# A change to a kernel

A Trainium2 kernel in Tile for eight cores. Each change is traced through the code before it is run; then its result is given, and at the end why.

## The inputs

From the reference program:

~~~python
kernel_name = 'mk_decoder_preln_d1_seqx_r4_672255'
~~~

The reference program's inputs, by name, type and shape, before any split over the cores:

~~~text
x: bfloat16 [32, 112, 256]
ctx_1024: bfloat16 [32, 375, 256]
L0_attn_W_qkv: bfloat16 [256, 768]
L0_attn_W_out: bfloat16 [256, 256]
L0_xattn_Wq: bfloat16 [256, 256]
L0_xattn_Wkv: bfloat16 [256, 512]
L0_xattn_Wo: bfloat16 [256, 256]
L0_xattn_rel_bias: bfloat16 [32, 16]
L0_ffn_router_w: bfloat16 [8, 256]
L0_ffn_gate_w: bfloat16 [8, 256, 512]
L0_ffn_gate_b: bfloat16 [8, 512]
L0_ffn_up_w: bfloat16 [8, 256, 512]
L0_ffn_up_b: bfloat16 [8, 512]
L0_ffn_down_w: bfloat16 [8, 512, 256]
L0_ffn_down_b: bfloat16 [8, 256]
~~~

## The kernel

This version passes the check below. Lines that stand in the diff are not repeated here, as marked.

~~~python
import numpy as np
import ml_dtypes
import concourse.bass as bass
from concourse import mybir
BF = mybir.dt.bfloat16
F32 = mybir.dt.float32
AF = mybir.ActivationFunctionType
OP = mybir.AluOpType
AX = mybir.AxisListType
PSUM = bass.MemoryType.PSUM
B, S, D, KC, H = 4, 112, 256, 375, 16
T = B * S
CH = [(0, 128), (128, 128), (256, 119)]
RUNS = [[15, 0], [14, 21], [13, 48], [12, 66], [11, 80], [10, 89], [9, 96], [8, 100], [7, 104], [6, 105], [5, 106],
        [4, 107], [3, 108], [2, 109], [1, 110], [0, 111], [17, 112], [18, 113], [19, 114], [20, 115], [21, 116],
        [22, 117], [23, 118], [24, 119], [25, 123], [26, 127], [27, 134], [28, 143], [29, 157], [30, 175], [31, 202]]
NF = 512
ORDER = [8 * g + 2 * r + p for r in range(4) for g in range(2) for p in range(2)]
def input_shard_spec():
    sh = (("core_a", "core_b", "hbm"), None, None)
    return {"x": sh, "ctx_1024": sh}
def _table(parts):
    off, o = {}, 0
    for n, a in parts.items():
        off[n] = (o, a.shape[1])
        o += a.shape[1]
    return np.concatenate(list(parts.values()), 1).astype(ml_dtypes.bfloat16), off
def _consts():
    c = {}
    c["ident"] = np.eye(128, dtype=np.float32)
    j = np.zeros((128, 112), np.float32)
    j[np.arange(112), 111 - np.arange(112)] = 1
    c["rev"] = j
    pm = np.zeros((128, 512), np.float32)
    col = np.arange(256)
    pm[:, :256] = (col // 16) % 2 == 0
    pm[:, 256:] = (col // 16) % 2 == 1
# ... lines 38 to 44 stand in the diff
        i1 = RUNS[n + 1][1] if n + 1 < len(RUNS) else NF
        oh[bk, i0:i1] = 1
    d["oh"] = oh
    sel = np.zeros((32, 8 * 128), np.float32)
    for e in range(8):
        sel[e, e * 128:(e + 1) * 128] = 1
    d["sel"] = sel
    return _table(c), _table(d)
def kernel(tc, ins, outs):
    nc = tc.nc
    (cb_np, off), (db_np, off2) = _consts()
    cdram = nc.inline_tensor(cb_np, name="cbtab")
    ddram = nc.inline_tensor(db_np, name="dbtab")
    fscr = nc.dram_tensor("fscr", [H, NF], BF)
    x, ctx = ins["x"], ins["ctx_1024"]
    V, A, G, PE = nc.vector, nc.scalar, nc.gpsimd, nc.tensor
    with tc.tile_pool(name="per", bufs=1) as per, tc.tile_pool(name="wk", bufs=2) as wk:
        x_sb = per.tile([S, B, D], BF, name="x_sb")
        nc.sync.dma_start(out=x_sb[:], in_=x.rearrange("b s d -> s b d"))
        relb = per.tile([32, H], BF, name="relb")
        nc.scalar.dma_start(out=relb[:], in_=ins["L0_xattn_rel_bias"][:, :])
        cb2 = per.tile([32, db_np.shape[1]], BF, name="cb2")
        nc.scalar.dma_start(out=cb2[:], in_=ddram[:, :])
        cb = per.tile([128, cb_np.shape[1]], BF, name="cb")
        nc.sync.dma_start(out=cb[:], in_=cdram[:, :])
        wqkv = per.tile([128, 2, 768], BF, name="wqkv")
        nc.scalar.dma_start(out=wqkv[:], in_=ins["L0_attn_W_qkv"].rearrange("(k p) n -> p k n", p=128))
        A.preload_act_table_set("natural_log_exp_and_others")
        ctx_sb = per.tile([128, 12, D], BF, name="ctx_sb")
        cf = ctx.rearrange("b k d -> (b k) d")
        nc.sync.dma_start(out=ctx_sb[:, 0:4, :], in_=cf[0:512, :].rearrange("(c p) d -> p c d", p=128))
        wkv = per.tile([128, 2, 512], BF, name="wkv")
        nc.sync.dma_start(out=wkv[:], in_=ins["L0_xattn_Wkv"].rearrange("(k p) n -> p k n", p=128))
        w256 = {}
        for n in ["L0_xattn_Wq", "L0_attn_W_out", "L0_xattn_Wo"]:
            w256[n] = per.tile([128, 2, 256], BF, name=n)
            nc.sync.dma_start(out=w256[n][:], in_=ins[n].rearrange("(k p) n -> p k n", p=128))
        nc.sync.dma_start(out=ctx_sb[:, 4:8, :], in_=cf[512:1024, :].rearrange("(c p) d -> p c d", p=128))
        nc.sync.dma_start(out=ctx_sb[:, 8:11, :], in_=cf[1024:1408, :].rearrange("(c p) d -> p c d", p=128))
        nc.sync.dma_start(out=ctx_sb[:92, 11, :], in_=cf[1408:1500, :])
        rw = per.tile([8, D], BF, name="rw")
        nc.sync.dma_start(out=rw[:], in_=ins["L0_ffn_router_w"][:, :])
        gbr = per.tile([64, 128], BF, name="gbr")
        nc.sync.dma_start(out=gbr[:32, :], in_=ins["L0_ffn_gate_b"].rearrange("e (c p) -> (e c) p", p=128))
        nc.sync.dma_start(out=gbr[32:, :], in_=ins["L0_ffn_up_b"].rearrange("e (c p) -> (e c) p", p=128))
        db = per.tile([8, D], BF, name="db")
        nc.sync.dma_start(out=db[:], in_=ins["L0_ffn_down_b"][:, :])
        wg = per.tile([128, 8, 2, 512], BF, name="wg")
        wu = per.tile([128, 8, 2, 512], BF, name="wu")
        wd = per.tile([128, 8, 4, 256], BF, name="wd")
        for e in range(8):
            nc.sync.dma_start(out=wg[:, e], in_=ins["L0_ffn_gate_w"][e].rearrange("(k p) f -> p k f", p=128))
            nc.sync.dma_start(out=wu[:, e], in_=ins["L0_ffn_up_w"][e].rearrange("(k p) f -> p k f", p=128))
            nc.sync.dma_start(out=wd[:, e], in_=ins["L0_ffn_down_w"][e].rearrange("(k p) f -> p k f", p=128))
        def C(n, p=128):
            o, w = off[n]
            return cb[:p, o:o + w]
        def C2(n, p=32):
            o, w = off2[n]
            return cb2[:p, o:o + w]
        ident, rev, cm0 = C("ident"), C("rev", 112), C("cmask", S)
        eps = per.tile([128, 1], F32, name="eps")
        V.memset(eps[:], 1e-5)
        identf = per.tile([112, 112], F32, name="identf")
        va = per.tile([S, B, H, 17], BF, name="va")
        vx = per.tile([128, B, 3, H, 17], BF, name="vx")
        ctxT = per.tile([128, 2, 1536], BF, name="ctxT")
        kxT = per.tile([128, 2, 1536], BF, name="kxT")
# ... lines 113 to 119 stand in the diff
        pcount = [0]
        EBm = per.tile([128, 3, H, S], BF, name="EBm")
        x2 = per.tile([S, B, D], F32, name="x2")
        x3 = per.tile([S, B, D], F32, name="x3")
        wqm = per.tile([128, 2, 2, 256], BF, name="wqm")
        wxm = per.tile([128, 2, 2, 256], BF, name="wxm")
        q2 = per.tile([128, 2, B, 2, S], BF, name="q2")
        kT = per.tile([128, 2, T], BF, name="kT")
        xnT = per.tile([128, 2, T], BF, name="xnT")
        xn3T = per.tile([128, 2, T], BF, name="xn3T")
        rwT = per.tile([128, 2, 8], F32, name="rwT")
        gub = per.tile([128, 64], F32, name="gub")
# ... lines 132 to 190 stand in the diff
                    i = 4 * i4 + j
                    n = 128 if i < 11 else 92
# ... lines 193 to 283 stand in the diff
                m8 = wk.tile([S, 8], F32, name="m8")
# ... lines 285 to 368 stand in the diff
                    cc.remote_dma_broadcast_einops(every[:], y_sb[:].rearrange("p b d -> p (b d)"), remote_sem=recv, repeat="R p f -> S p R f")
                    cc.wait_inc(recv, 16, acquire=[every[:]])
                if nb == 2:
                    for r in range(8):
# ... lines 373 to 376 stand in the diff
~~~

## The check

Each version is built for the chip and then run in the instruction-level simulator with its race detector on. The run must end, and the outputs must be finite and agree with the reference within bounds. A version can fail by a data race, a semaphore race, a deadlock, NaN or inf, wrong values, a read of memory that it has not written, or a refusal by the build. The simulator fills memory that was never written with NaN and refuses most reads of bytes that still belong to an earlier tile. Tile gives a tile its slot at its first write; tiles of one tag take their slots in the order in which the code first writes them, while other ready work may be reordered; a deadlock over slots is found when the kernel is built. The race detector takes semaphore waits and drains, with what follows from them, as order. Queue order serves between TensorE's matmuls and transposes, except in the row-tile case below; on another engine it does not order a compute instruction's write after an earlier compute instruction's read, whatever the distance. It also counts as data races, when nothing orders them, two engines on one PSUM bank and 32-partition quadrant, reads included; two matmuls from different row tiles of one tiling mode into one bank and quadrant; and two Pool instructions in which different Q7 cores both read or both write the same 16 partitions, the cores being counted from each operand's start partition. A wait on an engine's compute instruction covers its earlier compute instructions. Most reads of SBUF or PSUM bytes last written under another tensor's name are refused, padding included.

## Change 1, to the kernel above

~~~diff
--- before.py
+++ after.py
@@ -38,7 +38,7 @@
     c["pm"] = pm
     k = np.arange(128)[:, None]
     q = np.arange(112)[None, :]
-    c["cmask"] = ((k <= q) & (k > q - 64)).astype(np.float32)
+    c["cmask"] = np.tile(np.where((k <= q) & (k > q - 64), 0.0, -1e30), (1, 4)).astype(np.float32)
     d = {}
     oh = np.zeros((32, NF), np.float32)
     for n, (bk, i0) in enumerate(RUNS):
@@ -113,7 +113,7 @@
         G.memset(va[:, :, :, 16:17], 1.0)
         G.memset(vx[:, :, :, :, 16:17], 1.0)
         G.memset(ctxT[:, :, 1500:], 0.0)
-        NP = 5
+        NP = 6
         Pbuf = [per.tile([128, H * S + 16], BF, name=f"P{i}") for i in range(NP)]
         for p in Pbuf:
             G.memset(p[:, H * S:], 0.0)
@@ -131,60 +131,76 @@
         gub = per.tile([128, 64], F32, name="gub")
         gates = per.tile([S, B, 8], F32, name="gates")
         gT = per.tile([8, T + 16], BF, name="gT")
-        G.memset(gT[:, T:], 0.0)
-        for par in range(2):
-            for wm, src in ((wqm, wqkv[:, :, 0:256]),):
-                G.tensor_tensor(out=wm[:, par], in0=src, in1=C("pm")[:, 256 * par:256 * par + 256].unsqueeze(1).to_broadcast([128, 2, 256]), op=OP.mult)
-        def lnorm(src, dst, tagp, eng):
-            st = wk.tile([S, 6], F32, name="st" + tagp)
-            mv = wk.tile([S, 2], F32, name="mv" + tagp)
-            rs = wk.tile([S, 1], F32, name="rs" + tagp)
-            V.bn_stats(out=st[:], in_=src)
-            V.bn_aggr(out=mv[:], in_=st[:])
-            A.activation(out=rs[:], in_=mv[:, 1:2], func=AF.Ln, bias=eps[:S, :], scale=1.0)
-            A.activation(out=rs[:], in_=rs[:], func=AF.Exp, scale=-0.5)
-            eng.tensor_scalar(out=dst, in0=src, scalar1=mv[:, 0:1], scalar2=rs[:, 0:1], op0=OP.subtract, op1=OP.mult)
+        G.memset(gT[:], 0.0)
+        def newton_rsqrt(dst, var, tag, n):
+            vv = wk.tile([S, n], F32, name="nv" + tag)
+            t1 = wk.tile([S, n], F32, name="nt" + tag)
+            I32 = mybir.dt.int32
+            V.tensor_scalar(out=vv[:], in0=var, scalar1=1e-5, scalar2=None, op0=OP.add)
+            V.tensor_scalar(out=t1[:].bitcast(I32), in0=vv[:].bitcast(I32), scalar1=1, scalar2=None, op0=OP.logical_shift_right)
+            V.tensor_scalar(out=dst.bitcast(I32), in0=t1[:].bitcast(I32), scalar1=-1, scalar2=0x5F3759DF, op0=OP.mult, op1=OP.add)
+            for _ in range(3):
+                V.tensor_tensor(out=t1[:], in0=dst, in1=dst, op=OP.mult)
+                V.scalar_tensor_tensor(out=t1[:], in0=t1[:], scalar=-0.5, in1=vv[:], op0=OP.mult, op1=OP.mult)
+                V.scalar_tensor_tensor(out=dst, in0=t1[:], scalar=1.5, in1=dst, op0=OP.add, op1=OP.mult)
+        E = mybir.EngineType
         with tc.tile_pool(name="pS", bufs=2, space=PSUM) as pS, tc.tile_pool(name="pM", bufs=2, space=PSUM) as pM, \
-                tc.tile_pool(name="pO", bufs=2, space=PSUM) as pO:
+                tc.tile_pool(name="pO", bufs=2, space=PSUM) as pO, \
+                tc.manual_schedule(engines={E.PE, E.Activation, E.DVE}):
             def misc(shape, dt):
                 return pM.tile(shape, dt, name="misc")
-            ft = misc([H, NF], F32)
+            evi = [0]
+            def evac(out, in_, eng=None):
+                if eng is None:
+                    eng = "AV"[evi[0] % 2]
+                    evi[0] += 1
+                (A.copy if eng == "A" else V.tensor_copy)(out=out, in_=in_)
+            st1 = per.tile([S, B, 6], F32, name="st1")
+            mv1 = per.tile([S, B, 2], F32, name="mv1")
+            rs1 = per.tile([S, B], F32, name="rs1")
+            for b in range(B):
+                V.bn_stats(out=st1[:, b], in_=x_sb[:, b])
+            for b in range(B):
+                V.bn_aggr(out=mv1[:, b], in_=st1[:, b])
+            A.activation(out=rs1[:], in_=mv1[:, :, 1], func=AF.Ln, bias=eps[:S, :], scale=1.0)
+            A.activation(out=rs1[:], in_=rs1[:], func=AF.Exp, scale=-0.5)
             relp = per.tile([32, 4, 2, 2], BF, name="relp")
             V.tensor_copy(out=relp[:], in_=relb[:].rearrange("b (g r p) -> b r g p", g=2, r=4, p=2))
-            PE.matmul(ft[:], lhsT=relp[:].rearrange("b r g p -> b (r g p)"), rhs=C2("oh"), start=True, stop=True)
-            fsb = per.tile([H, NF], BF, name="fsb")
-            A.activation(out=fsb[:], in_=ft[:], func=AF.Exp)
-            G.dma_start(out=fscr[:, :], in_=fsb[:])
-            for c, (o, n) in enumerate(CH):
-                G.dma_start(out=EBm[:n, c], in_=bass.AP(tensor=fscr, offset=o, ap=[[1, n], [NF, H], [1, S]]))
-            def transp(src, dst, perm):
-                tp = misc([128, 2, S], BF)
-                for k in range(2):
-                    PE.transpose(tp[:, k, :], src[:, 128 * k:128 * k + 128], perm)
-                V.tensor_copy(out=dst, in_=tp[:])
-            for b in range(B):
-                xn = wk.tile([S, D], BF, name="xn")
-                lnorm(x_sb[:, b], xn[:], "1", V)
-                transp(xn, xnT[:, :, b * S:(b + 1) * S], ident[:S, :S])
-            for g in range(2):
-                for par in range(2):
-                    ps = misc([128, 512], F32)
+            for par in range(2):
+                V.tensor_tensor(out=wqm[:, par], in0=wqkv[:, :, 0:256],
+                                in1=C("pm")[:, 256 * par:256 * par + 256].unsqueeze(1).to_broadcast([128, 2, 256]), op=OP.mult)
+                G.tensor_tensor(out=wxm[:, par], in0=w256["L0_xattn_Wq"][:],
+                                in1=C("pm")[:, 256 * par:256 * par + 256].unsqueeze(1).to_broadcast([128, 2, 256]), op=OP.mult)
+            for bb in range(2):
+                tp = misc([128, 2, 2, S], BF)
+                for i in range(2):
+                    b = 2 * bb + i
+                    xn = wk.tile([S, D], BF, name="xn")
+                    V.tensor_scalar(out=xn[:], in0=x_sb[:, b], scalar1=mv1[:, b, 0:1], scalar2=rs1[:, b:b + 1], op0=OP.subtract, op1=OP.mult)
                     for k in range(2):
-                        PE.matmul(ps[:, :T], lhsT=wqm[:, par, k, 128 * g:128 * g + 128], rhs=xnT[:, k, :], start=k == 0, stop=k == 1)
-                    (A.copy if par else V.tensor_copy)(out=q2[:, g, :, par, :], in_=ps[:, :T].rearrange("p (b s) -> p b s", b=B))
+                        PE.transpose(tp[:, k, i, :], xn[:, 128 * k:128 * k + 128], ident[:S, :S])
+                evac(xnT[:, :, 2 * bb * S:2 * (bb + 1) * S], tp[:].rearrange("p k i s -> p k (i s)"))
+            def qkv_q(g, par):
                 ps = misc([128, 512], F32)
                 for k in range(2):
+                    PE.matmul(ps[:, :T], lhsT=wqm[:, par, k, 128 * g:128 * g + 128], rhs=xnT[:, k, :], start=k == 0, stop=k == 1)
+                evac(q2[:, g, :, par, :], ps[:, :T].rearrange("p (b s) -> p b s", b=B))
+            def qkv_k(g):
+                ps = misc([128, 512], F32)
+                for k in range(2):
                     PE.matmul(ps[:, :T], lhsT=wqkv[:, k, 256 + 128 * g:384 + 128 * g], rhs=xnT[:, k, :], start=k == 0, stop=k == 1)
-                (A.copy if g else V.tensor_copy)(out=kT[:, g, :], in_=ps[:, :T])
-            for bb in range(2):
+                evac(kT[:, g, :], ps[:, :T])
+            def qkv_v(bb):
                 ps = misc([S, 2, D], F32)
                 for i in range(2):
                     b = 2 * bb + i
                     for k in range(2):
                         PE.matmul(ps[:, i], lhsT=xnT[:, k, b * S:(b + 1) * S], rhs=wqkv[:, k, 512:], start=k == 0, stop=k == 1)
-                (A.copy if bb else V.tensor_copy)(out=va[:, 2 * bb:2 * bb + 2, :, 0:16], in_=ps[:].rearrange("p i (h d) -> p i h d", h=H))
-            for par in range(2):
-                G.tensor_tensor(out=wxm[:, par], in0=w256["L0_xattn_Wq"][:], in1=C("pm")[:, 256 * par:256 * par + 256].unsqueeze(1).to_broadcast([128, 2, 256]), op=OP.mult)
+                evac(va[:, 2 * bb:2 * bb + 2, :, 0:16], ps[:].rearrange("p i (h d) -> p i h d", h=H))
+            for g in range(2):
+                for par in range(2):
+                    qkv_q(g, par)
+                qkv_k(g)
             def ctx_tr(i4):
                 tp = misc([128, 2, 4, 128], BF)
                 for j in range(4):
@@ -193,91 +209,123 @@
                     for k in range(2):
                         PE.transpose(tp[:, k, j, :n], ctx_sb[:n, i, 128 * k:128 * k + 128], ident[:n, :n])
                 w = 512 if i4 < 2 else 476
-                A.copy(out=ctxT[:, :, 512 * i4:512 * i4 + w], in_=tp[:].rearrange("p k j s -> p k (j s)")[:, :, :w])
-            def ctx_k(i):
+                evac(ctxT[:, :, 512 * i4:512 * i4 + w], tp[:].rearrange("p k j s -> p k (j s)")[:, :, :w], "V")
+            def ctx_k(i, g):
                 o = 512 * i
-                n = 512
-                for g in range(2):
-                    ps = misc([128, 512], F32)
+                ps = misc([128, 512], F32)
+                for k in range(2):
+                    PE.matmul(ps[:], lhsT=wkv[:, k, 128 * g:128 * g + 128], rhs=ctxT[:, k, o:o + 512], start=k == 0, stop=k == 1)
+                evac(kxT[:, g, o:o + 512], ps[:], "A")
+            vxf = vx[:].rearrange("p b c h d -> p (b c) h d")
+            def ctx_v(j):
+                ps = misc([128, 2, D], F32)
+                for ii in range(2):
+                    b, c = divmod(2 * j + ii, 3)
+                    o = b * KC + CH[c][0]
                     for k in range(2):
-                        PE.matmul(ps[:, :n], lhsT=wkv[:, k, 128 * g:128 * g + 128], rhs=ctxT[:, k, o:o + n], start=k == 0, stop=k == 1)
-                    (A.copy if g else V.tensor_copy)(out=kxT[:, g, o:o + n], in_=ps[:, :n])
-            def ctx_v(b):
-                for cs in ((0, 1), (2,)):
-                    ps = misc([128, 2, D], F32)
-                    for ii, c in enumerate(cs):
-                        o = CH[c][0]
-                        for k in range(2):
-                            PE.matmul(ps[:, ii], lhsT=ctxT[:, k, b * KC + o:b * KC + o + 128], rhs=wkv[:, k, 256:], start=k == 0, stop=k == 1)
-                    A.copy(out=vx[:, b, cs[0]:cs[-1] + 1, :, 0:16], in_=ps[:, :len(cs)].rearrange("p i (h d) -> p i h d", h=H))
-            def attend(chunks, scale, mul, On):
-                O = pO.tile([128, H, 17], F32, name="O")
-                nch = len(chunks)
-                for ci, (n, kt, qmk, vv) in enumerate(chunks):
-                    P = Pbuf[pcount[0] % NP]
-                    pcount[0] += 1
-                    for t in range(2):
-                        Sp = pS.tile([128, 2, 512], F32, name="Sp")
-                        for g in range(2):
-                            for rr in range(2):
-                                r = 2 * t + rr
-                                PE.matmul(Sp[:n, rr, 224 * g:224 * g + 224], lhsT=kt(g, r), rhs=qmk(g, r), start=True, stop=True)
-                        A.activation(out=P[:n, t * 896:(t + 1) * 896].rearrange("p (a c) -> p a c", a=2),
-                                     in_=Sp[:n, :, :448], func=AF.Exp, scale=scale)
-                    m, eng = mul(ci, n)
-                    eng.tensor_tensor(out=P[:n, :H * S].rearrange("p (h s) -> p h s", h=H),
-                                      in0=P[:n, :H * S].rearrange("p (h s) -> p h s", h=H), in1=m, op=OP.mult)
-                    for pos in range(H):
-                        h = ORDER[pos]
-                        PE.matmul(O[:, h, :], lhsT=P[:n, pos * S:pos * S + 128], rhs=vv(h), start=ci == 0 and pos == 0,
-                                  stop=ci == nch - 1, skip_group_check=True)
+                        PE.matmul(ps[:, ii], lhsT=ctxT[:, k, o:o + 128], rhs=wkv[:, k, 256:], start=k == 0, stop=k == 1)
+                evac(vxf[:, 2 * j:2 * j + 2, :, 0:16], ps[:].rearrange("p i (h d) -> p i h d", h=H), "A")
+            def ctx_gen():
+                for i in range(3):
+                    ctx_tr(i)
+                    yield
+                    for g in range(2):
+                        ctx_k(i, g)
+                        yield
+                    for j in ((0,), (1, 2), (3, 4, 5))[i]:
+                        ctx_v(j)
+                        yield
+            def bias_gen():
+                ft = misc([H, NF], F32)
+                PE.matmul(ft[:], lhsT=relp[:].rearrange("b r g p -> b (r g p)"), rhs=C2("oh"), start=True, stop=True)
+                fsb = per.tile([H, NF], BF, name="fsb")
+                A.activation(out=fsb[:], in_=ft[:], func=AF.Exp)
+                G.dma_start(out=fscr[:, :], in_=fsb[:])
+                for c, (o, n) in enumerate(CH):
+                    G.dma_start(out=EBm[:n, c], in_=bass.AP(tensor=fscr, offset=o, ap=[[1, n], [NF, H], [1, S]]))
+                yield
+                V.tensor_copy(out=identf[:], in_=ident[:112, :112])
+                tb = misc([128, 2, 8], BF)
+                for k in range(2):
+                    PE.transpose(tb[:, k, :], rw[:, 128 * k:128 * k + 128], ident[:8, :8])
+                V.tensor_copy(out=rwT[:], in_=tb[:])
+                yield
+                tb = misc([128, 64], BF)
+                PE.transpose(tb[:], gbr[:], ident[:64, :64])
+                V.tensor_copy(out=gub[:], in_=tb[:])
+                yield
+            def transp(src, dst, perm, eng):
+                tp = misc([128, 2, S], BF)
+                for k in range(2):
+                    PE.transpose(tp[:, k, :], src[:, 128 * k:128 * k + 128], perm)
+                evac(dst, tp[:], eng)
+            def normalise(O):
+                On = wk.tile([S, D], BF, name="On")
                 rc = wk.tile([S, H], F32, name="rc")
                 V.reciprocal(out=rc[:], in_=O[:S, :, 16])
                 V.tensor_tensor(out=On[:].rearrange("p (h d) -> p h d", h=H), in0=O[:S, :, 0:16],
                                 in1=rc[:].unsqueeze(2).to_broadcast([S, H, 16]), op=OP.mult)
-            def outproj(On, perm, w, res, dst):
-                OT = wk.tile([128, 2, S], BF, name="OT")
-                transp(On, OT[:], perm)
+                return On
+            def outproj(OT, w, res, dst):
                 ps = misc([S, D], F32)
                 for k in range(2):
                     PE.matmul(ps[:], lhsT=OT[:, k, :], rhs=w256[w][:, k, :], start=k == 0, stop=k == 1)
                 V.tensor_tensor(out=dst, in0=ps[:], in1=res, op=OP.add)
-            def selfattn(b):
-                On = wk.tile([S, D], BF, name="On")
-                attend([(S, lambda g, r: kT[32 * r:32 * r + 32, g, b * S:(b + 1) * S],
-                         lambda g, r: q2[32 * r:32 * r + 32, g, b].rearrange("p j s -> p (j s)"),
-                         lambda h: va[:, b, h, :])], 0.25,
-                       lambda ci, n: (cm0.unsqueeze(1).to_broadcast([S, H, S]), G if b else V), On)
-                outproj(On, ident[:S, :S], "L0_attn_W_out", x_sb[:, b], x2[:, b])
-            def xattn(b):
+            def stats(src, tag):
+                st = wk.tile([S, 6], F32, name="st" + tag)
+                mv = wk.tile([S, 2], F32, name="mv" + tag)
+                V.bn_stats(out=st[:], in_=src)
+                V.bn_aggr(out=mv[:], in_=st[:])
+                return mv
+            qxs = {}
+            def chain_S(b, O):
+                On = normalise(O)
+                yield
+                OT = wk.tile([128, 2, S], BF, name="OT")
+                transp(On, OT[:], ident[:S, :S], "V")
+                yield
+                outproj(OT, "L0_attn_W_out", x_sb[:, b], x2[:, b])
+                mv = stats(x2[:, b], "2")
+                rs = wk.tile([S, 1], F32, name="rs2")
+                A.activation(out=rs[:], in_=mv[:, 1:2], func=AF.Ln, bias=eps[:S, :], scale=1.0)
+                A.activation(out=rs[:], in_=rs[:], func=AF.Exp, scale=-0.5)
+                yield
                 xn = wk.tile([S, D], BF, name="xn")
-                lnorm(x2[:, b], xn[:], "2", V)
+                V.tensor_scalar(out=xn[:], in0=x2[:, b], scalar1=mv[:, 0:1], scalar2=rs[:, 0:1], op0=OP.subtract, op1=OP.mult)
+                yield
                 xnT2 = wk.tile([128, 2, S], BF, name="xnT2")
-                transp(xn, xnT2[:], rev)
-                qx = wk.tile([128, 2, 2, S], BF, name="qx")
+                transp(xn, xnT2[:], rev, "V")
+                yield
+                qx = per.tile([128, 2, 2, S], BF, name=f"qx{b}")
                 ps = misc([128, 2, 2, S], F32)
                 for g in range(2):
                     for par in range(2):
                         for k in range(2):
                             PE.matmul(ps[:, g, par], lhsT=wxm[:, par, k, 128 * g:128 * g + 128], rhs=xnT2[:, k, :], start=k == 0, stop=k == 1)
-                V.tensor_copy(out=qx[:], in_=ps[:])
-                On = wk.tile([S, D], BF, name="On")
-                def mk(ci, o, n):
-                    return (n, lambda g, r: kxT[32 * r:32 * r + 32, g, b * KC + o:b * KC + o + n],
-                            lambda g, r: qx[32 * r:32 * r + 32, g].rearrange("p j s -> p (j s)"),
-                            lambda h: vx[:n, b, ci, h, :])
-                attend([mk(ci, o, n) for ci, (o, n) in enumerate(CH)], 1.0,
-                       lambda ci, n: (EBm[:n, ci], V), On)
-                outproj(On, rev, "L0_xattn_Wo", x2[:, b], x3[:, b])
-            def route(b):
+                evac(qx[:], ps[:], "V")
+                qxs[b] = qx
+                yield
+            def chain_X(b, O):
+                On = normalise(O)
+                yield
+                OT = wk.tile([128, 2, S], BF, name="OT")
+                transp(On, OT[:], rev, "V")
+                yield
+                outproj(OT, "L0_xattn_Wo", x2[:, b], x3[:, b])
+                mv = stats(x3[:, b], "3")
+                yield
+                rs = wk.tile([S, 1], F32, name="rs3")
+                newton_rsqrt(rs[:], mv[:, 1:2], "3", 1)
                 xf = wk.tile([S, D], F32, name="xf")
-                lnorm(x3[:, b], xf[:], "3", G)
+                V.tensor_scalar(out=xf[:], in0=x3[:, b], scalar1=mv[:, 0:1], scalar2=rs[:, 0:1], op0=OP.subtract, op1=OP.mult)
+                yield
                 tp = misc([128, 2, S], F32)
                 for k in range(2):
                     PE.transpose(tp[:, k, :], xf[:, 128 * k:128 * k + 128], identf[:])
                 xfT = wk.tile([128, 2, S], F32, name="xfT")
-                V.tensor_copy(out=xfT[:], in_=tp[:])
+                evac(xfT[:], tp[:], "A")
                 G.tensor_copy(out=xn3T[:, :, b * S:(b + 1) * S], in_=xfT[:])
+                yield
                 lg = misc([S, 8], F32)
                 for k in range(2):
                     PE.matmul(lg[:], lhsT=xfT[:, k, :], rhs=rwT[:, k, :], start=k == 0, stop=k == 1)
@@ -285,84 +333,191 @@
                 V.max(out=m8[:], in_=lg[:])
                 lgs = wk.tile([S, 8], F32, name="lgs")
                 V.tensor_scalar(out=lgs[:], in0=lg[:], scalar1=m8[:, 0:1], scalar2=None, op0=OP.subtract)
+                mk = wk.tile([S, 8], F32, name="mk")
+                V.tensor_scalar(out=mk[:], in0=lg[:], scalar1=m8[:, 1:2], scalar2=None, op0=OP.is_ge)
                 ex = wk.tile([S, 8], F32, name="ex")
                 zs = wk.tile([S, 1], F32, name="zs")
-                A.activation(out=ex[:], in_=lgs[:], func=AF.Exp, accum_out=zs[:])
+                if b < 2:
+                    A.activation(out=ex[:], in_=lgs[:], func=AF.Exp, accum_out=zs[:])
+                    yield
+                else:
+                    th = wk.tile([S, 8], F32, name="th")
+                    dn = wk.tile([S, 8], F32, name="dn")
+                    A.activation(out=th[:], in_=lgs[:], func=AF.Tanh, scale=0.5)
+                    yield
+                    V.tensor_scalar(out=dn[:], in0=th[:], scalar1=-1.0, scalar2=1.0, op0=OP.mult, op1=OP.add)
+                    V.reciprocal(out=dn[:], in_=dn[:])
+                    V.scalar_tensor_tensor(out=ex[:], in0=th[:], scalar=1.0, in1=dn[:], op0=OP.add, op1=OP.mult)
+                    V.tensor_reduce(out=zs[:], in_=ex[:], axis=AX.X, op=OP.add)
                 em = wk.tile([S, 8], F32, name="em")
-                V.scalar_tensor_tensor(out=em[:], in0=lg[:], scalar=m8[:, 1:2], in1=ex[:], op0=OP.is_ge, op1=OP.mult)
+                V.tensor_tensor(out=em[:], in0=mk[:], in1=ex[:], op=OP.mult)
                 sm = wk.tile([S, 1], F32, name="sm")
                 V.tensor_reduce(out=sm[:], in_=em[:], axis=AX.X, op=OP.add)
                 V.scalar_tensor_tensor(out=sm[:], in0=zs[:], scalar=1e-9, in1=sm[:], op0=OP.mult, op1=OP.add)
                 V.reciprocal(out=sm[:], in_=sm[:])
                 V.tensor_scalar(out=gates[:, b], in0=em[:], scalar1=sm[:, 0:1], scalar2=None, op0=OP.mult)
+                yield
                 gp = misc([8, S], F32)
                 PE.transpose(gp[:], gates[:, b], identf[:])
                 V.tensor_copy(out=gT[:, b * S:(b + 1) * S], in_=gp[:])
-            def prep():
-                V.tensor_copy(out=identf[:], in_=ident[:112, :112])
-                tb = misc([128, 2, 8], BF)
-                for k in range(2):
-                    PE.transpose(tb[:, k, :], rw[:, 128 * k:128 * k + 128], ident[:8, :8])
-                V.tensor_copy(out=rwT[:], in_=tb[:])
-                tb = misc([128, 64], BF)
-                PE.transpose(tb[:], gbr[:], ident[:64, :64])
-                V.tensor_copy(out=gub[:], in_=tb[:])
-            selfattn(0)
-            ctx_tr(0)
-            ctx_k(0)
-            ctx_v(0)
-            selfattn(1)
-            xattn(0)
-            ctx_tr(1)
-            ctx_k(1)
-            ctx_v(1)
-            selfattn(2)
-            xattn(1)
-            prep()
-            route(0)
-            ctx_tr(2)
-            ctx_k(2)
-            ctx_v(2)
-            selfattn(3)
-            xattn(2)
-            route(1)
-            ctx_v(3)
-            xattn(3)
-            route(2)
-            route(3)
-        with tc.tile_pool(name="pY", bufs=1, space=PSUM) as pY, tc.tile_pool(name="pG", bufs=2, space=PSUM) as pG:
-            o = outs[0].rearrange("(r b) s d -> s r b d", r=8)
-            pbs = per.tile([128, 8, T], BF, name="pbs")
-            for e in range(8):
-                pb = pG.tile([128, 512], F32, name="pb")
-                PE.matmul(pb[:, :T], lhsT=C2("sel", 8)[:, e * 128:(e + 1) * 128], rhs=gT[:, :T], start=True, stop=True)
-                (A.copy if e % 2 else V.tensor_copy)(out=pbs[:, e], in_=pb[:, :T])
-            for (b0, nb) in ((0, 2), (2, 1), (3, 1)):
+                yield
+            units = [("S", b, 0) for b in range(B)] + [("X", b, c) for b in range(B) for c in range(3)]
+            POOLC = 0
+            Ps, Os, Sps = {}, {}, {}
+            def score(hs):
+                kind, b, c = units[hs // 2]
+                t = hs % 2
+                Sp = pS.tile([128, 2, 512], F32, name="Sp")
+                Sps[hs] = Sp
+                n = S if kind == "S" else CH[c][1]
+                if kind == "S":
+                    for rr in range(2):
+                        PE.matmul(Sp[:, rr, :448], lhsT=ident[:S, :], rhs=cm0, start=True, stop=False, skip_group_check=True)
+                for g in range(2):
+                    for rr in range(2):
+                        r = 2 * t + rr
+                        if kind == "S":
+                            kk = kT[32 * r:32 * r + 32, g, b * S:(b + 1) * S]
+                            qq = q2[32 * r:32 * r + 32, g, b]
+                        else:
+                            o = b * KC + CH[c][0]
+                            kk = kxT[32 * r:32 * r + 32, g, o:o + n]
+                            qq = qxs[b][32 * r:32 * r + 32, g]
+                        PE.matmul(Sp[:n, rr, 224 * g:224 * g + 224], lhsT=kk, rhs=qq.rearrange("p j s -> p (j s)"),
+                                  start=kind == "X", stop=True, skip_group_check=True)
+            def expo(hs):
+                kind, b, c = units[hs // 2]
+                t = hs % 2
+                n = S if kind == "S" else CH[c][1]
+                if t == 0:
+                    Ps[hs // 2] = Pbuf[pcount[0] % NP]
+                    pcount[0] += 1
+                P = Ps[hs // 2]
+                A.activation(out=P[:n, t * 896:(t + 1) * 896].rearrange("p (a c) -> p a c", a=2),
+                             in_=Sps[hs][:n, :, :448], func=AF.Exp, scale=0.25 if kind == "S" else 1.0)
+            def mult(hs):
+                kind, b, c = units[hs // 2]
+                if kind == "S":
+                    return
+                t = hs % 2
+                n = CH[c][1]
+                P = Ps[hs // 2]
+                (G if c == POOLC else V).tensor_tensor(out=P[:n, t * 896:(t + 1) * 896].rearrange("p (h s) -> p h s", h=8),
+                                                       in0=P[:n, t * 896:(t + 1) * 896].rearrange("p (h s) -> p h s", h=8),
+                                                       in1=EBm[:n, c, 8 * t:8 * t + 8], op=OP.mult)
+            avn = {}
+            def av(hs):
+                kind, b, c = units[hs // 2]
+                t = hs % 2
+                key = (kind, b)
+                if key not in Os:
+                    Os[key] = pO.tile([128, H, 17], F32, name="O")
+                    avn[key] = 0
+                tot = 2 if kind == "S" else 6
+                O, P = Os[key], Ps[hs // 2]
+                n = S if kind == "S" else CH[c][1]
+                for pos in range(8 * t, 8 * t + 8):
+                    h = ORDER[pos]
+                    vv = va[:, b, h, :] if kind == "S" else vx[:n, b, c, h, :]
+                    PE.matmul(O[:, h, :], lhsT=P[:n, pos * S:pos * S + 128], rhs=vv, start=avn[key] == 0 and pos == 8 * t,
+                              stop=avn[key] == tot - 1, skip_group_check=True)
+                avn[key] += 1
+                if avn[key] == tot:
+                    chains.append(chain_S(b, O) if kind == "S" else chain_X(b, O))
+                    owner[id(chains[-1])] = key
+            chains, owner = [], {}
+            done = set()
+            def advance(lst, k=99):
+                for gen in list(lst)[:k]:
+                    try:
+                        next(gen)
+                    except StopIteration:
+                        lst.remove(gen)
+                        done.add(owner.get(id(gen)))
+            bg = [bias_gen()]
+            qkv_v(0)
+            cx = [ctx_gen()]
+            vdone = [False]
+            pend_mult, pend_av = [], []
+            NH = 2 * len(units)
+            score(0)
+            hs = 0
+            step = 0
+            scored = 1
+            while hs < NH or pend_av or pend_mult:
+                assert step < 200
+                while scored <= hs + 1 and scored < NH:
+                    kind, b, c = units[scored // 2]
+                    if not (kind == "S" or ("S", b) in done):
+                        break
+                    score(scored)
+                    scored += 1
+                did = None
+                if hs < scored and hs < NH:
+                    expo(hs)
+                    did = hs
+                    hs += 1
+                for h2 in pend_mult:
+                    mult(h2)
+                    k2 = units[h2 // 2]
+                    pend_av.append((step + (5 if k2[0] == "X" and k2[2] == POOLC else 1), h2))
+                pend_mult = [did] if did is not None else []
+                for it in [p for p in pend_av if p[0] <= step]:
+                    pend_av.remove(it)
+                    av(it[1])
+                advance(chains)
+                if step == 0:
+                    qkv_v(1)
+                else:
+                    advance(cx, 1)
+                    advance(bg, 1)
+                step += 1
+            xchains = list(chains)
+            def moe_group(b0, nb, side):
                 t0, n = b0 * S, nb * S
-                Y = pY.tile([128, nb, D], F32, name=f"Y{b0 % 2}")
+                pbs = wk.tile([128, 8, 224], BF, name="pbs")
+                for e in range(8):
+                    pb = misc([128, 512], F32)
+                    PE.matmul(pb[:, :n], lhsT=C2("sel", 8)[:, e * 128:(e + 1) * 128], rhs=gT[:, t0:t0 + n], start=True, stop=True)
+                    evac(pbs[:, e, :n], pb[:, :n])
+                Y = pO.tile([128, nb, D], F32, name="O")
                 for i in range(nb):
                     PE.matmul(Y[:, i, :], lhsT=gT[:, (b0 + i) * S:(b0 + i) * S + 128], rhs=db[:], start=i == 0, stop=False, skip_group_check=True)
+                hbuf = {}
+                def down(e):
+                    h = hbuf.pop(e)
+                    for i in range(nb):
+                        for f in range(4):
+                            PE.matmul(Y[:, i, :], lhsT=h[:, f, i * S:i * S + 128], rhs=wd[:, e, f, :], start=False,
+                                      stop=e == 7 and f == 3, skip_group_check=True)
                 for e in range(8):
                     h = wk.tile([128, 4, 224 + 16], BF, name="h", bufs=3)
                     sl = wk.tile([128, 4, n], BF, name="sl")
                     G.memset(h[:, :, n:n + 16], 0.0)
-                    for f in range(4):
-                        gp = pG.tile([128, 512], F32, name="gp")
-                        up = pG.tile([128, 512], F32, name="up")
-                        for k in range(2):
-                            PE.matmul(gp[:, :n], lhsT=wg[:, e, k, 128 * f:128 * f + 128], rhs=xn3T[:, k, t0:t0 + n], start=k == 0, stop=k == 1)
-                        for k in range(2):
-                            PE.matmul(up[:, :n], lhsT=wu[:, e, k, 128 * f:128 * f + 128], rhs=xn3T[:, k, t0:t0 + n], start=k == 0, stop=k == 1)
-                        A.activation(out=sl[:, f, :], in_=gp[:, :n], func=AF.Silu, bias=gub[:, 4 * e + f:4 * e + f + 1])
-                        V.scalar_tensor_tensor(out=h[:, f, :n], in0=up[:, :n], scalar=gub[:, 32 + 4 * e + f:33 + 4 * e + f],
-                                               in1=sl[:, f, :], op0=OP.add, op1=OP.mult)
-                    V.tensor_tensor(out=h[:, :, :n], in0=h[:, :, :n], in1=pbs[:, e, t0:t0 + n].unsqueeze(1).to_broadcast([128, 4, n]), op=OP.mult)
-                    for i in range(nb):
-                        for f in range(4):
-                            PE.matmul(Y[:, i, :], lhsT=h[:, f, i * S:i * S + 128], rhs=wd[:, e, f, :], start=False,
-                                      stop=e == 7 and f == 3, skip_group_check=True)
+                    for ff in range(2):
+                        gu = pS.tile([128, 2, 512], F32, name="Sp")
+                        for f2 in range(2):
+                            f = 2 * ff + f2
+                            for j, w in enumerate((wg, wu)):
+                                for k in range(2):
+                                    PE.matmul(gu[:, f2, j * n:(j + 1) * n], lhsT=w[:, e, k, 128 * f:128 * f + 128], rhs=xn3T[:, k, t0:t0 + n],
+                                              start=k == 0, stop=k == 1)
+                        for f2 in range(2):
+                            f = 2 * ff + f2
+                            A.activation(out=sl[:, f, :], in_=gu[:, f2, 0:n], func=AF.Silu, bias=gub[:, 4 * e + f:4 * e + f + 1])
+                            V.scalar_tensor_tensor(out=h[:, f, :n], in0=gu[:, f2, n:2 * n], scalar=gub[:, 32 + 4 * e + f:33 + 4 * e + f],
+                                                   in1=sl[:, f, :], op0=OP.add, op1=OP.mult)
+                        advance(side)
+                    V.tensor_tensor(out=h[:, :, :n], in0=h[:, :, :n], in1=pbs[:, e, :n].unsqueeze(1).to_broadcast([128, 4, n]), op=OP.mult)
+                    hbuf[e] = h
+                    if e:
+                        down(e - 1)
+                down(7)
                 y_sb = per.tile([S, nb, D], BF, name=f"y{b0}")
                 V.tensor_tensor(out=y_sb[:], in0=Y[:S], in1=x3[:, b0:b0 + nb], op=OP.add)
+                send(b0, nb, y_sb)
+            o = outs[0].rearrange("(r b) s d -> s r b d", r=8)
+            def send(b0, nb, y_sb):
                 every = per.tile([S, 8, nb * D], BF, name=f"every{b0}")
                 with tc.collective(replica_groups=[list(range(8))], shared_outs=[every[:]], sems=1) as cc:
                     (recv,) = cc.sems
@@ -373,4 +528,11 @@
                         nc.sync.dma_start(out=o[:, r, b0:b0 + nb, :], in_=every[:, r].rearrange("p (b d) -> p b d", b=nb))
                 else:
                     for q in range(2):
-                        (nc.scalar if q else nc.sync).dma_start(out=o[:, 4 * q:4 * q + 4, b0, :], in_=every[:, 4 * q:4 * q + 4])
+                        nc.sync.dma_start(out=o[:, 4 * q:4 * q + 4, b0, :], in_=every[:, 4 * q:4 * q + 4])
+            while not (("X", 0) in done and ("X", 1) in done):
+                advance(xchains)
+            moe_group(0, 2, xchains)
+            while xchains:
+                advance(xchains)
+            moe_group(2, 1, [])
+            moe_group(3, 1, [])
~~~

### Trace

1. Hunks in order.
   - `cmask` becomes an additive table of 0 or -1e30, 448 columns wide.
   - `NP` goes from 5 to 6.
   - `gT` is zeroed whole, `newton_rsqrt` is new, and PE, Activation and DVE run under `tc.manual_schedule`.
   - Layer norm 1 is batched. The projections become functions, and the context and bias work become generators.
   - Attention becomes `score`/`expo`/`mult`/`av`, driven by a step loop with chains (tags `Sp`, `misc`, `O`, `On`, `OT`, `qx{b}`).
   - Routing uses Tanh for `b >= 2`.
   - The MoE moves into the same PSUM pools (`Sp`, `O`, `misc`), `pbs` moves to `wk`, and the last output DMAs all go to sync.

2. Mask. `np.tile(...,(1,4))` gives (128, 448), and `cm0 = C("cmask", S)` is [112, 448]. The matmul `lhsT=ident[:S, :]`, `rhs=cm0` writes 128 rows by 448 columns of each bank with `start=True`. The scores follow with `start=kind == "X"`, which is False for S, so they add where the bits are set. Products 0 × -1e30 are zero, and exp(0.25 × about -1e30) is 0. Column order (g, par, s) is four blocks of 112, so the tiling matches.

3. Do different row tiles meet in one bank? Bank `rr` takes `r = 2 * t + rr` for both g, hence one 32-row tile per bank. Slots alternate with t: even half-steps use r 0,1 and odd ones r 2,3. The mask matmul has K=112, a full-height tile, so it is not another row tile of the scores' own mode. The check names pairs of one tiling mode, and queue order covers the mask-then-score pair. This is the least comfortable PE pair, but nothing printed breaks it.

4. PSUM space: `Sp` is 4 KiB × 2 = 4 banks, `misc` 2, `O` 2; total 8. `Y` with nb=2 is 2 × 256 × 4 = 2048 B, one bank. `misc` at its largest is 2048 B.

5. Step loop, first trips. Step s runs `expo(s)`, and S units reach `av` at s+2. `av(1)` at step 3 creates chain S0, whose segments run at steps 3 to 8 and end at 9. At step 8 `score(8)` is unit X0, and `("S", 0) in done` is false; steps 8 and 9 do no exponent. At step 10 `score(8)` and `score(9)` go out, needing `expo(6)` and `expo(7)`, both already issued. `step < 200` holds, since the loop ends near step 35.

6. Is anything read before its writer in program order? `ctx_gen` advances once per step from 1: tr0 at 1, k at 2 and 3, v0 at 4, tr1 at 5, k at 6 and 7, v1 and v2 at 8 and 9, tr2 at 10, k at 11 and 12, v3 to v5 at 13 to 15. X0 at step 10 reads `kxT` 0..374, written by step 3. X1 at step 16 reads up to 749, written by 7. X2 at 22 and X3 at 28 follow step 12. `ctx_v(2)` reads `ctxT` to 759, under 1024; `ctx_v(5)` reads to 1509, and 1500 up was cleared by `G.memset(ctxT[:, :, 1500:], 0.0)`. `EBm` is issued at step 1 and `identf`, `rwT` at 2, `gub` at 3, all before use. `qkv_v(1)` at step 0 precedes S2.

7. `av` for t=0 at pos 7 reads columns 784..911, of which 896..911 belong to t=1. Are they written? The t=1 exponent is issued one step after t=0's, and `av(t=0)` comes at least two steps after. `mult` of t=1 also precedes that `av` in the same step. Those columns feed only O rows 112..127, which nobody reads.

8. Accumulation in O. For X0, c=0 goes to `step + 5`: its halves reach av at 16 and 17, while c=1 arrives at 14 and 15, and c=2 at 16 and 17. The first av, c=1 t=0, has `avn[key] == 0 and pos == 8 * t`, so one start clears the bank; other heads find clear bits and overwrite. `avn` reaches 6 at step 17. Heads of the earlier half get no `stop`; the Trainium skill's PSUM page says that flag has no observable effect, and `skip_group_check` is set.

9. Pbuf reuse: unit u writes at s and is last read at s+7; unit u+6 writes at s+12 or later. No overwrite precedes a read in program order.

10. Slots under fixed order. In a tag with two slots, a cycle needs a third tile written before the first's last reader is issued. Every `misc` tile is written and read within one segment. `On` and `OT` live one segment; S chains start two steps apart, X chains six. `mv2` lives from segment 3 to 4. X chains run 17..25, 23..31, 29 on, 35 on; their `ex`, `zs`, `th` live two segments. `O`: S2's first av at step 6 follows S0's normalise at 3. `Sp`: `score(hs+1)` follows `expo(hs-1)`. `h` with 3 slots: `down(e-1)` is issued inside trip e, before the memset of e+2. For `moe_group(0, 2)`, X3's normalise was issued in the last step. No cycle is found.

11. Newton: the shift on int32 is raw. The multiply by -1 and add go through fp32, which loses about six low bits of the guess. Three iterations, y(1.5 - 0.5·v·y²), absorb that. Both inputs are SBUF, and the new operands are legal for DVE.

12. Tanh: (1+t)/(1-t) with t = tanh(x/2) equals exp(x), and x ≤ 0 keeps 1-t within [1, 2]. The maximum gives 1, so there is no division by zero.

13. MoE. `gu[:, f2, ...]` holds gate at 0..223 and up at 224..447. The second start clears bits only, after the gate sum is finished. A reads bank f2 and V reads it afterwards because V needs `sl`. `gT` columns 224..239 read in group 0 are zero or later values, initialised by `G.memset(gT[:], 0.0)`, and land in unread rows. `h` pads are cleared at n..n+15, and the reads end at 240 or 128.

14. SBUF growth: P +3616, cmask +672, `qx` +1792, `pbs` +7168, plus small tiles. The visible total is about 172 KB in `per` and 33 KB in `wk`, near 205 KB against about 212,800 B, leaving roughly 8 KB. A few lines are left out of the print.

15. Pool operations all start at partition 0, so cores keep their own 16 partitions. The Activation queue issues no DMA inside the manual region. The collective's lines between the printed ones are unchanged; how it behaves inside `manual_schedule` is not visible.

16. Forecast: no fault on the printed lines. The riskiest new access is the score accumulating onto the mask matmul in one bank, closed by one row tile per bank (`r = 2 * t + rr`) and queue order. The remaining risk is a builder check or a slot cycle in the manual order. A pass is expected.

Verdict before the run: it passes the check (chance of passing: 76 in 100).

### Result

The version passed the check.

## Why change 1 passed

A near version read memory that it had not written, or went out of bounds:

~~~text
concourse.bass_interp.WorkerFailure: Worker process crashed during simulation: 1 (exit code 1), 2 (exit code 1), 3 (exit code 1), 4 (exit code 1), 5 (exit code 1), 6 (exit code 1), 7 (exit code 1), 8 (exit code 1)
Worker 1 raised RuntimeError: Attempt to read data for sbuf tensor gT_192 (id: 46) accessed memory that's partially uninitialized
(The other workers' errors are in this exception's `raised`, and on stderr.)
~~~

From that version to this one:

~~~diff
--- before.py
+++ after.py
@@ -132,5 +132,5 @@
         gates = per.tile([S, B, 8], F32, name="gates")
         gT = per.tile([8, T + 16], BF, name="gT")
-        G.memset(gT[:, T:], 0.0)
+        G.memset(gT[:], 0.0)
         def newton_rsqrt(dst, var, tag, n):
             vv = wk.tile([S, n], F32, name="nv" + tag)
~~~

The place that could most easily have broken is the batch-1 gate matmul in `moe_group(0, 2, xchains)`: `lhsT=gT[:, (b0 + i) * S:(b0 + i) * S + 128]` reads columns 112 to 239. Columns 224 to 239 belong to batch 2.

The step loop ends after step 35. Chain X2 ran from step 29, so it has done seven segments, and its `V.tensor_copy(out=gT[:, b * S:(b + 1) * S], in_=gp[:])` is the eighth. X0 and X1 ended at steps 25 and 31, so the `while not` loop adds nothing. The matmul is issued before the group's first `advance(side)`, so in program order those 16 columns lack batch 2's gates.

`G.memset(gT[:], 0.0)` gives them zeros. They reach only rows 112 to 127 of `Y[:, 1, :]`, which `in0=Y[:S]` leaves out.

The near version cleared only `gT[:, T:]`, columns 448 to 463. Its message names `gT_192` as "partially uninitialized"; the message does not name the reader, but by the issue order above this matmul is the only read of `gT` in the code that meets columns not yet written. The rule, that most reads of unwritten bytes are refused, comes from the check and the message.

In the earlier kernel `route(2)` and `route(3)` preceded the MoE, so the pad memset was enough.

On a chip. No chip run of this version is shown, and a pass in the simulator leaves that open.

The trace in hindsight. The forecast was right. Step 13 decided it: it found "columns 224..239 read in group 0" and quoted the memset that closes them. Its "zero or later values" can be narrowed to zeros, since X2's gate write is issued after that matmul.

Step 14 is false in "`pbs` +7168". The earlier `pbs` was already 8 × 448 × 2 = 7168 B, and two slots of 8 × 224 × 2 = 3584 B make the same, so growth is 0. Its "33 KB in `wk`" is also too high: the tiles there come to about 25 KB, which makes about 197 KB with `per` and leaves about 15 KB.

Step 6 is false in "X1 at step 16", "X2 at 22" and "X3 at 28" as score reads: `score` runs one half-step ahead, first at 15, 21 and 27. The keys are still ready by 3, 7 and 12.

Step 14 is false again in "A few lines are left out of the print": every line of the kernel stands in the listing or in the diff. Step 10 miscounts in "`On` and `OT` live one segment": each is written in one segment and read in the next, still before a third tile of its tag is written. The pass settles the space, step 15's collective and step 10's slots for this build.

To carry over. When a change starts a consumer before all producers of a shared tile have been issued, recount each padded read, here 128 columns for 112 valid ones, against the writes issued before it, and check that an initial write covers the overhang.
